# A change to a kernel

A Trainium2 kernel in raw Bass. Each change is traced through the code before it is run; then its result is given, and at the end why.

## The inputs

The reference program's inputs, by name, type and shape:

~~~text
L0_attn_hidden_states: float32 [4, 256, 512]
L0_attn_Wqkv: float32 [512, 544]
L0_attn_Wo: float32 [512, 512]
L0_ffn_router_w: float32 [512, 16]
L0_ffn_router_b: float32 [16]
L0_ffn_router_bias: float32 [16]
L0_ffn_ew1: float32 [16, 512, 128]
L0_ffn_eb1: float32 [16, 128]
L0_ffn_ew2: float32 [16, 512, 128]
L0_ffn_eb2: float32 [16, 128]
L0_ffn_ew3: float32 [16, 128, 512]
L0_ffn_eb3: float32 [16, 512]
L0_ffn_sw1: float32 [512, 256]
L0_ffn_sb1: float32 [256]
L0_ffn_sw2: float32 [512, 256]
L0_ffn_sb2: float32 [256]
L0_ffn_sw3: float32 [256, 512]
L0_ffn_sb3: float32 [512]
~~~

## The kernel

This version passes the check below. Parts that the changes do not touch are left out, as marked.

~~~python
from contextlib import ExitStack
import numpy as np
import concourse.bass as bass
from concourse import mybir
from concourse.alu_op_type import AluOpType as ALU
F32 = mybir.dt.float32
BF16 = mybir.dt.bfloat16
I32 = mybir.dt.int32
U32 = mybir.dt.uint32
ACT = mybir.ActivationFunctionType
AX_X = mybir.AxisListType.X
ds = bass.ds
P = 128
BATCH, SEQ, DIM = 4, 256, 512
TOKENS = BATCH * SEQ
NT = TOKENS // P
KC = DIM // P
E, GROUPS, INTER = 16, 4, 128
SHARED = 256
CHOICES = 2
JOBS = CHOICES * TOKENS // P + E - 1
JOBS_LEAST = CHOICES * TOKENS // P
ROWS_Y = CHOICES * TOKENS
# ... lines 24 to 31 left out
HEADS, HD = 32, 16
QT = SEQ // P
NEG = -1e30
EPS = 1e-5
QPART = (0, 0, 0, 1, 1, 2)
KPART = (0, 1, 2, 0, 1, 0)
STEP = 16
STEPS = P // STEP - 1
SPREAD = len(QPART)
R_REST = SPREAD * HD
R_MAX = R_REST + 6 + QT * STEPS
ROWS = R_MAX + 3
# ... lines 44 to 46 left out
C_ID, C_IOTA, C_PIDX, C_ROW, C_PART, C_END = 0, 128, 256, 257, 273, 275
B_UP, B_ONE, B_ID, B_MASK, B_END = 0, 128, 256, 384, 512
def bf16_parts(a):
    parts, rest = [], a.astype(np.float64)
    for _ in range(3):
# ... lines 52 to 54 left out
        parts.append(part)
        rest = rest - part
    return np.stack(parts)
def shape_constants():
# ... lines 59 to 63 left out
    const_f[:, C_ROW:C_ROW + CHOICES * NT] = (np.arange(CHOICES * NT) * P - ROWS_Y)[None, :]
# ... lines 65 to 72 left out
    slopes = (2.0 ** (-2.0 ** (-(np.log2(HEADS) - 3)))) ** np.arange(1, HEADS + 1, dtype=np.float64)
    slopes = slopes.astype(np.float32).astype(np.float64)
    pos = np.arange(SEQ, dtype=np.float64)
    rows_q = np.concatenate([
        np.broadcast_to(bf16_parts(slopes)[:, :, None], (3, HEADS, SEQ)),
        bf16_parts(-slopes[:, None] * pos[None, :])])
    at = np.arange(SEQ)
    steps = [(t, n) for t in range(QT) for n in range(1, STEPS + 1)]
    step_q = np.stack([np.where((at // P == t) & (at % P // STEP < n), NEG, 0.0) for t, n in steps])
    step_k = np.stack([(at // P == t) & (at % P // STEP == n) for t, n in steps])
    rows_q = np.concatenate([rows_q, np.broadcast_to(step_q[:, None, :], (len(steps), HEADS, SEQ))]).astype(np.float32)
    rows_k = np.concatenate([np.tile(pos, (3, 1)), np.ones((3, SEQ)), step_k, np.ones((3, SEQ))])
    rows_k = np.repeat(rows_k[:, None, :], BATCH, 1).astype(np.float32)
    return {"const_f": const_f, "const_b": const_b, "rows_q": np.ascontiguousarray(rows_q), "rows_k": rows_k}
def build(nc, x_in, wqkv_in, wo_in, rw_in, rb_in, rbias_in, ew1, eb1, ew2, eb2, ew3, eb3,
          sw1, sb1, sw2, sb2, sw3, sb3, const_f, const_b, rows_q, rows_k, out):
    with ExitStack() as ctx:
        def sb(name, shape, dt=F32):
            return ctx.enter_context(nc.sbuf_tensor(name, shape, dt))
        sems = {}
        def sem(name):
            if name not in sems:
                sems[name] = ctx.enter_context(nc.semaphore(name))
            return sems[name]
        xn_dram = nc.dram_tensor("xn_dram", (TOKENS, DIM), F32).ap()
# ... lines 98 to 104 stand in the diff
        w3 = sb("w3", [P, E, DIM])
        turns = sb("turns", [P, KC * (DIM + 2 * HD)])
        sw12 = turns[:, 0:KC * 2 * SHARED].rearrange("p (c f) -> p c f", c=KC)
        wqkv = turns[:].rearrange("p (c f) -> p c f", c=KC)
        turns2 = sb("turns2", [P, KC * DIM])
        sw3s = turns2[:, 0:SHARED // P * DIM].rearrange("p (c d) -> p c d", d=DIM)
        wo = turns2[:].rearrange("p (c d) -> p c d", d=DIM)
        rw = sb("rw", [P, KC, 2 * E])
        cf = sb("cf", [P, C_END])
        cb = sb("cb", [P, B_END], BF16)
        b12x = sb("b12x", [3, (E + 2) * 2 * INTER], BF16)
        e3x = sb("e3x", [GROWS, DIM], BF16)
        rbc = sb("rbc", [P, 2, E])
# ... lines 118 to 123 stand in the diff
        ident = cf[:, C_ID:C_ID + P]
        iota = cf[:, C_IOTA:C_IOTA + P]
        upper = cb[:, B_UP:B_UP + P]
        ones = cb[:, B_ONE:B_ONE + P]
        identb = cb[:, B_ID:B_ID + P]
        mask = cb[:, None, B_MASK:B_MASK + P].to_broadcast([P, 2, P])
        WORDS = 16912
        arena = sb("arena", [P, WORDS])
        used = {"ffn": 0, "att": 0}
        def view(kind, shape, dt=F32, at=None):
            n = int(np.prod(shape[1:]))
            words = n if dt != BF16 else (n + 1) // 2
            if at is None:
                at = used[kind]
                used[kind] += words
                assert used[kind] <= WORDS, (kind, used[kind])
            v = arena[0:shape[0], at:at + words]
            if dt != F32:
                v = v.bitcast(dt)
            if len(shape) == 2:
                return v
            names = "abcd"[:len(shape) - 1]
            return v.rearrange(f"p ({' '.join(names)}) -> p {' '.join(names)}",
                               **{c: s for c, s in zip(names, shape[1:])})
# ... lines 148 to 154 stand in the diff
        gateT = view("ffn", [GROWS, NT, P], BF16)
        early = used["ffn"]
        rowu = view("ffn", [P, JP], U32)
        rowl = view("ffn", [P, LAST], U32)
        listu = view("ffn", [P, JP], U32)
        xg_at = used["ffn"]
        xg = view("ffn", [P, 2, DIM])
        xgT = view("ffn", [P, 2, KC, P])
        onehot_p = view("ffn", [P, CHOICES * NT, P], BF16, at=xg_at)
        onehot_j = view("ffn", [P, CHOICES * NT, 2, JP], BF16, at=xg_at + CHOICES * NT * P // 2)
        jcmp = view("ffn", [1, JP, E], at=xg_at + CHOICES * NT * P // 2 + CHOICES * NT * JP)
# ... lines 166 to 179 left out
        oh = view("ffn", [P, CHOICES, NT, E])
# ... lines 181 to 186 left out
        slot = view("ffn", [P, CHOICES, NT])
        sloti = view("ffn", [P, CHOICES, NT], I32)
        sji = view("ffn", [P, 2, CHOICES * NT], I32)
        sjf = view("ffn", [P, 2, CHOICES * NT])
# ... lines 191 to 194 left out
        qside = view("att", [P, 2, HEADS, SEQ], BF16)
        kT = view("att", [P, BATCH, SEQ], BF16)
        aT_at = used["att"]
        aT0 = view("att", [P, KC, P])
        oT = view("att", [P, SEQ])
        rec = view("att", [P, QT, 4])
        m3 = view("att", [P, HEADS, 3])
        nm = view("att", [P, QT, HEADS])
        mr = view("att", [QT * HEADS, P])
        mp = view("att", [QT * HEADS, 3, P], BF16)
        vv = view("att", [P, BATCH, QT, 32])
        kp = view("att", [HD, 3, SEQ], BF16, at=aT_at)
        kvT = view("att", [2 * HD, SEQ])
# ... lines 208 to 210 left out
        xaT0 = view("att", [P, KC, SEQ])
        aT = (aT0, xaT0.rearrange("p c t -> p (c t)")[:, 0:KC * P].rearrange("p (c q) -> p c q", c=KC))
        pr_at = used["att"]
        pr = view("att", [P, 2, 2, 3 * 2 * P])
        xaT = (xaT0, view("att", [P, KC, SEQ], at=pr_at))
        rb = view("att", [P, 2, SEQ], at=pr_at + KC * SEQ)
        qp = view("att", [P, 3, KC, SEQ], BF16, at=pr_at + 2 * 3 * 2 * P)
        def pr_blocks(par, pair):
            return pr[:, par, pair, :].rearrange("p (n h q) -> p n h q", n=3, h=2)
        ps = ctx.enter_context(nc.psum_tensor("ps", [P, 8, 512], F32))
# ... lines 221 to 225 left out
        PS_ST, PS_S, PS_O, PS_A = 0, 4, 6, 7
        def bc(ap, shape):
            return ap.to_broadcast(shape)
        b12f = hT[0:E + 2, 0, :]
        b12p = ysb[0:E + 2, 0, 0:3 * INTER].bitcast(BF16).rearrange("p (k f) -> p k f", k=3)
        e3f = xgT[0:GROWS, 0].rearrange("p c q -> p (c q)")
        e3t = xgT[0:GROWS, 1].rearrange("p c q -> p (c q)")
# ... lines 233 to 254 stand in the diff
                nc.sync.dma_start(xn_dram[t * P:(t + 1) * P, :], xn[:, t, :]).then_inc(sem("xn_out"), 16)
            if f == 1:
                nc.sync.wait_ge(sem("a_wo"), NT)
                nc.sync.dma_start(sw3s, sw3.rearrange("(c p) d -> p c d", p=P)).then_inc(sem("wo_in"), 16)
            if f == 0:
                for e in range(0, E, EG):
                    for part in range(2):
# ... lines 262 to 266 left out
            outs = nc.sync.to_reg(16 * rest + 32)
            nc.sync.wait_ge(sem(f"y_out{f}_1"), outs)
            nc.sync.wait_ge(sem(f"y_out{f}_0"), outs)
            nc.sync.wait_ge(sem("y_end"), 16 * (f + 1))
            def y_rows(tiles):
                for t in tiles:
                    nc.sync.dma_start(yg[:, t], y_dram.rearrange("(c n) d -> n c d", c=CHOICES)[t * P:(t + 1) * P]).then_inc(sem(f"yg{t}"), 16)
# ... lines 274 to 279 left out
                nc.sync.wait_ge(sem("s_z"), NT)
                nc.sync.dma_start(wo, wo_in.rearrange("(c p) n -> p c n", p=P)).then_inc(sem("wo_in"), 16)
        def att_sp():
            sp = nc.sync
            def outs(b, items=range(len(ITEMS))):
                for n in items:
# ... lines 286 to 292 stand in the diff
                p = b % 2
                for c in range(first // 8, last // 8):
# ... lines 295 to 307 stand in the diff
                rows = [slice(q * HEADS + heads.start, q * HEADS + heads.stop) for q in range(QT)]
                sp.wait_ge(sem("m_parts"), 2 * b + half + 1)
                for q in range(QT):
                    sp.dma_start(m_dram[p, :, rows[q], :].rearrange("k r q -> r k q"), mp[rows[q]]).then_inc(sem("m_out"), 16)
# ... lines 312 to 323 stand in the diff
            outs(3)
            m_rows(0, 1)
            sp.wait_ge(sem("a_k"), BATCH)
            sp.wait_ge(sem("a_q"), KC * BATCH)
            sp.dma_start(sw12[:, :, 0:SHARED], sw1.rearrange("(c p) f -> p c f", p=P)).then_inc(sem("sw_in"), 16)
            sp.dma_start(sw12[:, :, SHARED:], sw2.rearrange("(c p) f -> p c f", p=P)).then_inc(sem("sw_in"), 16)
            for b in range(BATCH):
                if b + 2 < BATCH:
                    q_rows(b + 2, 0, HEADS // 2)
                if b + 1 < BATCH:
                    m_rows(b + 1, 0)
                if b + 2 < BATCH:
                    q_rows(b + 2, HEADS // 2, HEADS)
# ... lines 337 to 339 left out
        def _(sp):
            for n in range(0, NT, 2):
                sp.dma_start(x[:, n:n + 2, :], x_in[n * P:(n + 2) * P, :].rearrange("(t p) d -> p t d", p=P)).then_inc(sem(f"x_in{n // 2}"), 16)
            sp.wait_ge(sem("pool_set"), 1)
            sp.dma_start(rw[:, :, 0:E], rw_in.rearrange("(c p) e -> p c e", p=P)).then_inc(sem("small_in"), 16)
            sp.dma_start(rbc[:, 0, :], rb_in.partition_broadcast(P)).then_inc(sem("small_in"), 16)
            sp.dma_start(rbc[:, 1, :], rbias_in.partition_broadcast(P)).then_inc(sem("small_in"), 16)
            for n in range(len(EPART)):
                sp.dma_start(e3f[n * E:(n + 1) * E, :], eb3).then_inc(sem("e3_in"), 16)
            sp.dma_start(e3f[len(EPART) * E:, :], sb3.partition_broadcast(len(EPART))).then_inc(sem("e3_in"), 16)
            sp.dma_start(b12f[0:E, 0:INTER], eb1).then_inc(sem("bias_in"), 16)
            sp.dma_start(b12f[0:E, INTER:2 * INTER], eb2).then_inc(sem("bias_in"), 16)
            sp.dma_start(b12f[E:E + 1, :], sb1.rearrange("(a d) -> a d", a=1)).then_inc(sem("bias_in"), 16)
            sp.dma_start(b12f[E + 1:E + 2, :], sb2.rearrange("(a d) -> a d", a=1)).then_inc(sem("bias_in"), 16)
            sp.wait_ge(sem("bias_split"), 5)
            sp.dma_start(b12_dram.rearrange("k e f -> e k f"), b12p).then_inc(sem("bias_out"), 16)
            experts_in(sp, 0, 1)
            sp.wait_ge(sem("bias_out"), 16)
            sp.dma_start(b12x[:], b12_dram.rearrange("k e f -> k (e f)")).then_inc(sem("bias_out"), 16)
# ... lines 359 to 361 left out
            for t in range(NT):
                sp.wait_ge(sem("comb"), NT + t + 1)
                sp.dma_start(out[t * P:(t + 1) * P, :], x[:, t, :]).then_inc(sem("stored"), 16)
            sp.wait_ge(sem("stored"), 16 * NT)
# ... lines 366 to 390 left out
        def gate_parts(f):
# ... lines 392 to 397 left out
            def part(n, count=1):
                return gparts[:, :, n * E:(n + count) * E].rearrange("p t (n e) -> p t n e", e=E)
# ... lines 400 to 406 left out
        def ln_rstd(f, n):
            nc.gpsimd.wait_ge(sem("var"), 2 * f + n + 1)
            at = slice(LN[f][n][0], LN[f][n][-1] + 1)
            nc.gpsimd.tensor_tensor(rstd[:, at], varE[:, at], neghalf[:, at], ALU.pow).then_inc(sem("rstd"), 1)
# ... lines 411 to 454 left out
        def att_pool():
            pool = nc.gpsimd
            def parts(b, n):
                c, i = ITEMS[n], len(ITEMS) * b + n
                r, low = (rb[:, i % 2], qp[:, :, c, :]) if c is not None else (rb[0:HD, i % 2], kp)
                pool.wait_ge(sem("rest"), i + 1)
                pool.tensor_copy(low[:, 1, :], r).then_inc(sem("part"), 1)
                pool.wait_ge(sem("part"), i + 1)
# ... lines 463 to 477 stand in the diff
            for b in (2, 3):
                for n in range(len(ITEMS)):
                    parts(b, n)
            def later_zero(n):
                for pair in range(2):
                    pool.wait_ge(sem("exp"), 2 * n + pair + 1)
# ... lines 484 to 486 left out
            for b in range(BATCH):
                for q in range(HEADS // 4):
# ... lines 489 to 502 left out
        def xn_bank(f, t):
            return (PS_XT if f == 0 else PS_S) + t % 2
# ... lines 505 to 507 left out
        def ffn_act(f):
# ... lines 509 to 521 left out
            def shared(first, last):
                for t in range(first, last + 1):
                    if t > first:
                        act.wait_ge(sem("s_ht"), NT * f + t)
                        act.copy(hT[:, (t - 1) % 2, :], ps[:, PS_HT, SHARED * ((t - 1) % 2):SHARED * ((t - 1) % 2 + 1)]).then_inc(sem("s_hT"), 1)
                    if t == 4 and first == 0:
# ... lines 528 to 530 left out
                    if t < last and not (f == 1 and t < EARLY):
# ... lines 532 to 558 left out
        def att_act():
            act = nc.scalar
            def xa_copy(b, tiles):
                if b >= 2:
                    act.wait_ge(sem("a_q"), KC * (b - 1))
                    act.wait_ge(sem("a_k"), b - 1)
                for t in tiles:
                    act.wait_ge(sem("a_xt"), QT * b + t + 1)
                    act.copy(xaT[b % 2][:, :, t * P:(t + 1) * P],
                             ps[:, xa_bank(b, t), :].rearrange("p (c q) -> p c q", c=KC)).then_inc(sem("a_xaT"), 1)
            def item(b, n):
                c = ITEMS[n]
# ... lines 571 to 577 stand in the diff
                else:
                    act.wait_ge(sem("a_q"), KC * b + c + 1)
                    if b >= 1:
                        act.wait_ge(sem(f"q_out{c}"), 16 * b)
                    act.copy(qp[:, 0, c, :], ps[:, PS_ST + c, 0:SEQ]).then_inc(sem("q1"), 1)
            def outputs(n):
                act.wait_ge(sem("pv"), n + 1)
                if n >= 1:
                    act.wait_ge(sem("ot"), n)
                act.copy(oT[:], ps[:, PS_O, 0:SEQ]).then_inc(sem("oT"), 1)
# ... lines 588 to 590 left out
            def exps(n):
                if n == 0:
                    act.wait_ge(sem("a_q"), KC * BATCH)
                    act.wait_ge(sem("a_k"), BATCH)
                    act.wait_ge(sem("parts"), len(ITEMS) * BATCH)
                if n == 1:
                    for c in range(KC):
# ... lines 598 to 605 left out
            for b in range(BATCH):
                for n in range(len(ITEMS)):
# ... lines 608 to 613 left out
            for b in range(BATCH):
                for q in range(HEADS // 4):
# ... lines 616 to 647 left out
        def ln_stats(f, n):
# ... lines 649 to 658 left out
            at = slice(tiles[0], tiles[-1] + 1)
            dve.tensor_scalar(varE[:, at], mv[:, at, 1], EPS, None, ALU.add).then_inc(sem("var"), 1)
        def ln_rows(f, t):
            dve = nc.vector
            dve.wait_ge(sem("rstd"), 2 * f + 1 + [t in tiles for tiles in LN[f]].index(True))
            dve.tensor_scalar(xn[:, t, :], x[:, t, :], mv[:, t, 0:1], rstd[:, t:t + 1],
                              ALU.subtract, ALU.mult).then_inc(sem("xn"), 1)
        def ffn_dve(f):
            dve = nc.vector
            count = [0]
            chain = sem(f"chain{f}")
            def link(ins):
                count[0] += 1
                ins.then_inc(chain, 1)
                dve.wait_ge(chain, count[0])
# ... lines 674 to 727 left out
            def experts():
# ... lines 729 to 735 left out
                dve.tensor_scalar(hv[:], etop[:, :, 0:CHOICES], 0.5, None, ALU.mult)
# ... lines 737 to 744 left out
            def slots(between):
# ... lines 746 to 766 left out
                for c in range(CHOICES):
# ... lines 768 to 776 left out
                n = CHOICES * NT
# ... lines 778 to 791 left out
            def pairs_x(t):
                dve.wait_ge(sem(f"yg{t}"), 16 * (f + 1))
                if t < BIASED:
                    dve.wait_ge(sem("biased"), BIASED * f + t + 1)
                else:
                    dve.wait_ge(sem("s_x"), NT * f + t + 1)
                link(dve.scalar_tensor_tensor(out=x[:, t, :], in0=yg[:, t, 0, :], scalar=hv[:, t, 0:1], in1=x[:, t, :],
                                              op0=ALU.mult, op1=ALU.add))
                dve.scalar_tensor_tensor(out=x[:, t, :], in0=yg[:, t, 1, :], scalar=hv[:, t, 1:2], in1=x[:, t, :],
                                         op0=ALU.mult, op1=ALU.add).then_inc(sem("comb"), 1)
# ... lines 802 to 829 left out
            def rows_out(j, par, first=False):
                dve.wait_ge(sem(f"y{f}"), j + 1)
                if not first:
# ... lines 833 to 845 left out
            rows_out(0, 0, first=True)
            gated(3, 1)
            rows_out(1, 1, first=True)
# ... lines 849 to 858 left out
            if f == 1:
                shared_h(7)
                shared_x(6)
                for t in range(NT - 1):
                    pairs_x(t)
                shared_x(7)
                pairs_x(7)
            return pairs_x, shared_h, shared_x
        chain_a = [0]
        def link_a(ins):
            chain_a[0] += 1
            ins.then_inc(sem("chain_a"), 1)
            nc.vector.wait_ge(sem("chain_a"), chain_a[0])
        def att_stats(b):
            dve = nc.vector
            dve.wait_ge(sem("comb"), 2 * b + 2)
# ... lines 875 to 888 left out
        def att_dve(pairs_x, shared_h, shared_x):
            dve = nc.vector
            link = link_a
            def rest(b, n):
                c, i = ITEMS[n], len(ITEMS) * b + n
                if i >= 2:
                    dve.wait_ge(sem("parts"), i - 1)
                if c is None:
                    dve.wait_ge(sem("kvT"), b + 1)
                    dve.scalar_tensor_tensor(out=rb[0:HD, i % 2], in0=kvT[0:HD, :], scalar=HD ** -0.5, in1=kp[:, 0, :],
                                             op0=ALU.mult, op1=ALU.subtract).then_inc(sem("rest"), 1)
                else:
                    dve.wait_ge(sem("q1"), KC * b + c + 1)
                    dve.tensor_tensor(rb[:, i % 2], ps[:, PS_ST + c, 0:SEQ], qp[:, 0, c, :], ALU.subtract).then_inc(sem("rest"), 1)
            def values(b):
                dve.wait_ge(sem("a_v"), b + 1)
                dve.tensor_copy(vv[:, b, :, 0:HD], ps[:, PS_A, SEQ:SEQ + QT * 2 * HD].rearrange("p (t d) -> p t d", t=QT)[:, :, HD:]).then_inc(sem("v_in"), 1)
            def maxima(b, h, bank):
                dve.wait_ge(sem("s_done"), HEADS * b + h + 1)
                dve.tensor_reduce(m3[:, h:h + 1, :], ps[:, bank, 0:3 * P].rearrange("p (n k) -> p n k", n=3),
                                  AX_X, ALU.max).then_inc(sem("s_max"), 1)
            def maxima_signed(b, half):
                hs = slice(half * HEADS // 2, (half + 1) * HEADS // 2)
                dve.wait_ge(sem("s_max"), HEADS * b + hs.stop)
                link(dve.tensor_tensor(m3[:, hs, 1], m3[:, hs, 1], m3[:, hs, 2], ALU.max))
                dve.tensor_scalar(nm[:, 0, hs], m3[:, hs, 0], -1.0, None, ALU.mult)
                dve.tensor_scalar(nm[:, 1, hs], m3[:, hs, 1], -1.0, None, ALU.mult).then_inc(sem("m_nm"), 1)
            def maxima_parts(b, half):
                n = 2 * b + half
# ... lines 918 to 924 stand in the diff
                dve.tensor_tensor(mp[:, 2, :], mr[:], mp[:, 1, :], ALU.subtract).then_inc(sem("m_parts"), 1)
            def normalise(n):
                b, q = n // 8, n % 8
                o = ps[:, PS_A, 0:QT * P].rearrange("p (t h d) -> p t h d", t=QT, h=4)
                dve.wait_ge(sem("ot"), n + 1)
                dve.reciprocal(rec[:], o[:, :, :, HD]).then_inc(sem("a_rec"), 1)
                dve.wait_ge(sem("a_rec"), n + 1)
                dve.tensor_tensor(attn[b % 2][:, :, q * 4 * HD:(q + 1) * 4 * HD].rearrange("p t (h d) -> p t h d", h=4), o[:, :, :, 0:HD],
                                  bc(rec[:, :, :, None], [P, QT, 4, HD]), ALU.mult).then_inc(sem("normed"), 1)
            def residual(b, t):
                dve.wait_ge(sem("a_wo"), QT * b + t + 1)
                at = QT * b + t
                dve.tensor_tensor(x[:, at, :], ps[:, at_bank(b, t), :], x[:, at, :], ALU.add).then_inc(sem("att_x"), 1)
# ... lines 938 to 941 left out
            pairs_x(0)
            shared_h(7)
            pairs_x(1)
            att_stats(0)
            shared_x(6)
            shared_x(7)
            att_norm(0)
# ... lines 949 to 971 stand in the diff
            rest(1, 3)
# ... lines 973 to 990 stand in the diff
                more = b + 1 < BATCH
                for q in range(HEADS // 4):
                    n = 8 * b + q
                    if q == 0 and b >= 1:
                        maxima_signed(b, 1)
                    if q == 4 and more:
                        maxima_signed(b + 1, 0)
                    if more:
                        maxima(b + 1, 4 * q, PS_S)
                        maxima(b + 1, 4 * q + 1, PS_S + 1)
                    if n >= 2:
                        normalise(n - 2)
                    if more:
                        maxima(b + 1, 4 * q + 2, PS_S)
                        maxima(b + 1, 4 * q + 3, PS_S + 1)
                    if q == 0 and b >= 1:
                        maxima_parts(b, 1)
                    if q == 4 and more:
                        maxima_parts(b + 1, 0)
# ... lines 1010 to 1014 left out
                    if b + 1 == BATCH and q in (2, 3, 4, 5):
                        if q == 2:
                            dve.wait_ge(sem("st_done"), HEADS // 2 * b)
# ... lines 1018 to 1029 left out
        def xn_turn(f, t):
# ... lines 1031 to 1034 left out
            for c in range(KC):
                ins = pe.transpose(ps[:, xn_bank(f, t), c * P:(c + 1) * P], xn[:, t, c * P:(c + 1) * P], ident)
            ins.then_inc(sem("xt"), 1)
        def shared_up(f, t, chunks):
            pe = nc.tensor
            o = ps[:, PS_GU + t % 2, :]
            if 0 in chunks and t >= 2:
                pe.wait_ge(sem("s_h"), NT * f + t - 1)
            for c in chunks:
                pe.matmul(o, xnT[:, t, c, :], sw12[:, c, :], start=(c == 0), stop=False)
            if KC - 1 in chunks:
# ... lines 1046 to 1048 left out
        def ffn_pe(f):
# ... lines 1050 to 1059 left out
            for c in range(KC):
                for j in range(NT // 2):
                    for t in range(2):
                        ins = pe.matmul(ps[32 * j:32 * j + 32, PS_XT, t * P:(t + 1) * P], rw[:, c, :], xnT[:, 2 * j + t, c, :],
                                        start=(c == 0 and t == 0), stop=(c == KC - 1), skip_group_check=True)
            ins.then_inc(sem("lt"), 1)
            def logits():
                pe.wait_ge(sem("lgT"), f + 1)
                for t in range(2):
                    ins = pe.transpose(ps[:, PS_MISC, t * P:(t + 1) * P], lgT[:, t * P:(t + 1) * P], ident)
# ... lines 1070 to 1074 left out
            def shared_turn(t):
# ... lines 1076 to 1078 left out
                for c in range(SHARED // P):
                    ins = pe.transpose(ps[:, PS_HT, (t % 2) * SHARED + c * P:(t % 2) * SHARED + (c + 1) * P],
                                       hh[:, t % 2, c * P:(c + 1) * P], ident)
# ... lines 1082 to 1104 left out
            def listing():
                pe.wait_ge(sem("onehot"), f + 1)
                n = CHOICES * NT
# ... lines 1108 to 1124 left out
            def shared(first, last):
                for t in range(first, last + 1):
                    up = t < last and not (f == 1 and t < EARLY)
                    if up:
                        shared_up(f, t, (0, 1))
                    if t > first:
# ... lines 1131 to 1135 left out
                    if t > first:
                        shared_down(t - 1)
                    if t == 3 and first == 0:
                        ranks()
                        gates()
                    if t == 5 and first == 0:
# ... lines 1142 to 1151 left out
            def turn(j, par, n):
                pe.wait_ge(sem(f"xg{f}_{par}"), n)
                for c in range(KC):
                    ins = pe.transpose(ps[:, PS_XT + par, c * P:(c + 1) * P], xg[:, par, c * P:(c + 1) * P], ident)
# ... lines 1156 to 1158 left out
            def up(j, par, e, before=None):
                pe.wait_ge(sem(f"xgT{f}"), j + 1)
                if before is not None:
# ... lines 1162 to 1164 left out
                for c in range(KC):
                    ins = pe.matmul(o, xgT[:, par, c, :], w12[:, ds(e, 1), c, :], start=False, stop=(c == KC - 1))
                ins.then_inc(sem(f"gu{f}"), 1)
            def h_turn(j, par):
                pe.wait_ge(sem(f"h{f}"), j + 1)
                if not (type(j) is int and j < 1):
                    pe.wait_ge(sem(f"hT{f}"), j)
                pe.transpose(ps[:, PS_HT, P * par:P * par + P], hh[:, par, 0:INTER], ident).then_inc(sem(f"ht{f}"), 1)
            def down(j, par, e, before=None):
                pe.wait_ge(sem(f"hT{f}"), j + 1)
                if before is not None:
# ... lines 1176 to 1215 left out
            shared_up(f, 6, range(KC))
            shared_up(f, 7, range(KC))
# ... lines 1218 to 1223 left out
        def att_pe():
            pe = nc.tensor
            pe.wait_ge(sem("s_x"), NT)
            def xa_turn(b, t):
                pe.wait_ge(sem("a_xn"), QT * b + t + 1)
                if b >= 1:
                    pe.wait_ge(sem("a_xaT"), QT * b + t if b >= 2 else QT)
# ... lines 1231 to 1251 stand in the diff
                    ins = pe.transpose(ps[:, PS_A, SEQ + q * 2 * HD:SEQ + (q + 1) * 2 * HD], kvT[:, q * P:(q + 1) * P], cf[0:2 * HD, C_ID:C_ID + 2 * HD])
                ins.then_inc(sem("a_v"), 1)
            def scores(b, h, bank):
                p = b % 2
                n = HEADS * b + h
                if n >= 2:
                    pe.wait_ge(sem("s_max"), HEADS if b == 1 and h < 2 else n - 1)
                if h % (HEADS // 2) == 0:
                    half = h // (HEADS // 2)
                    if (b, half) != (1, 1):
                        pe.wait_ge(sem(f"q_in{p}{half}"), Q_INS[half] * (b // 2 + 1 if half == 0 or p == 0 else 1))
                o = ps[:, bank, :]
                pe.matmul(o.rearrange("p (n k) -> p n k", k=P)[:, 0:3:2, :], identb, mask, start=True, stop=True)
                pe.matmul(o[:, 0:P], qside[0:R_MAX, p, h, 0:P], kT[0:R_MAX, b, 0:P], start=False, stop=True, skip_group_check=True)
                pe.matmul(o[:, P:3 * P], qside[0:R_MAX, p, h, P:2 * P], kT[0:R_MAX, b, :], start=False, stop=True,
                          skip_group_check=True).then_inc(sem("s_done"), 1)
            def scores_t(b, g):
# ... lines 1269 to 1275 left out
                pe.matmul(ps[:, bank, :].rearrange("p (t h q) -> p h t q", t=QT, h=2), kT[0:ROWS, b, 0:P],
                          qside[0:ROWS, p, 2 * g:2 * g + 2, :].rearrange("r h (t q) -> r h t q", t=QT), start=True, stop=True)
                pe.matmul(ps[:, bank + 1, 0:2 * P], kT[0:ROWS, b, P:2 * P], qside[0:ROWS, p, 2 * g:2 * g + 2, P:2 * P],
                          start=True, stop=True).then_inc(sem("st_done"), 1)
            def weigh(n):
# ... lines 1281 to 1284 left out
                for k in range(QT):
                    for h in range(4):
                        o = ps[32 * h:32 * h + 32, PS_O, k * P:SEQ].rearrange("p (t q) -> p t q", q=P)
# ... lines 1288 to 1290 left out
            def turn_back(n):
                pe.wait_ge(sem("oT"), n + 1)
                if n >= 1:
                    pe.wait_ge(sem("normed"), n)
                for q in range(QT):
                    ins = pe.transpose(ps[:, PS_A, q * P:(q + 1) * P], oT[:, q * P:(q + 1) * P], ident)
# ... lines 1297 to 1303 stand in the diff
                    ins = pe.transpose(ps[:, at_bank(b, t), c * P:(c + 1) * P], attn[b % 2][:, t, c * P:(c + 1) * P], ident)
                ins.then_inc(sem("a_at"), 1)
            def out_product(b, t):
                pe.wait_ge(sem("a_aT"), QT * b + t + 1)
# ... lines 1308 to 1315 stand in the diff
                    scores(0, h, PS_S + 1 + h % 2)
            for t in range(QT):
                xa_turn(0, t)
# ... lines 1319 to 1333 stand in the diff
                        if b + 1 < BATCH:
                            xa_turn(b + 1, 0)
                            if b == 0:
                                xa_turn(b + 1, 1)
                if 1 <= b < BATCH - 1:
                    xa_turn(b + 1, 1)
            pe.wait_ge(sem("v_in"), BATCH)
            max_turn(0, 1)
            pe.wait_ge(sem("rest"), len(ITEMS) * BATCH)
            for b in range(BATCH):
                more = b + 1 < BATCH
                for q in range(HEADS // 4):
                    n = 8 * b + q
                    if (b, q) == (0, 0):
                        pe.wait_ge(sem("rows1_in"), 16)
                    if (b, q) == (1, 1):
                        pe.wait_ge(sem("wo_in"), 16)
                    if more:
                        scores(b + 1, 4 * q, PS_S)
                    scores_t(b, 2 * q)
# ... lines 1354 to 1367 stand in the diff
                    if more:
                        scores(b + 1, 4 * q + 2, PS_S)
                    scores_t(b, 2 * q + 1)
                    if more:
                        scores(b + 1, 4 * q + 3, PS_S + 1)
                    if n == 1:
                        pe.wait_ge(sem("s_max"), HEADS)
# ... lines 1375 to 1390 stand in the diff
            turn_back(last - 1)
            xn_turn(1, 0)
            weigh(last)
            xn_turn(1, 1)
            turn_back(last)
            xn_turn(1, 2)
            xn_turn(1, 3)
            attn_turn(BATCH - 1, 0)
            pe.wait_ge(sem("oT"), last + 1)
# ... lines 1400 to 1406 left out
            for t in range(EARLY):
                shared_up(1, t, range(KC))
# ... lines 1409 to 1417 left out
def kernel(**inputs):
# ... lines 1419 to 1426 left out
    for name, a in named.items():
# ... lines 1428 to 1430 left out
        args.append(nc.dram_tensor(f"in_{name}_dram", a.shape, _mybir.dt.from_np(a.dtype), kind="ExternalInput").ap())
    args.append(nc.dram_tensor("out_0_dram", (TOKENS, DIM), _mybir.dt.float32, kind="ExternalOutput").ap())
    build(nc, *args)
    r = _run(nc, [arrays], core_ids=[0])
    return r.results[0]["out_0_dram"].reshape(BATCH, SEQ, DIM)
~~~

## The check

Each version is built for the chip and then run in the instruction-level simulator with its race detector on. The run must end, and the outputs must be finite and agree with the reference within bounds. A version can fail by a data race, a semaphore race, a deadlock, NaN or inf, wrong values, a read of memory that it has not written, or a refusal by the build. The simulator fills memory that was never written with NaN and refuses most reads of bytes that still belong to an earlier tile.

## Change 1, to the kernel above

~~~diff
--- before.py
+++ after.py
@@ -98,7 +98,7 @@
         y_dram = nc.dram_tensor("y_dram", (ROWS_Y, DIM), F32).ap()
         b12_dram = nc.dram_tensor("b12_dram", (3, E + 2, 2 * INTER), BF16).ap()
         q_dram = nc.dram_tensor("q_dram", (BATCH, 3, DIM, SEQ), BF16).ap()
-        k_dram = nc.dram_tensor("k_dram", (BATCH, 3, HD, SEQ), BF16).ap()
+        k_dram = nc.dram_tensor("k_dram", (BATCH, HD, len(KPART), SEQ), BF16).ap()
         m_dram = nc.dram_tensor("m_dram", (2, 3, QT * HEADS, P), BF16).ap()
         x = sb("x", [P, NT, DIM])
         w12 = sb("w12", [P, E, KC, 2 * INTER])
@@ -118,6 +118,7 @@
         neghalf = sb("neghalf", [P, NT])
         mark = sb("mark", [P, 2])
         st = sb("st", [P, NT, 6])
+        hv = sb("hv", [P, NT, CHOICES])
         mv = sb("mv", [P, NT, 2])
         varE = sb("varE", [P, NT])
         rstd = sb("rstd", [P, NT])
@@ -148,7 +149,6 @@
         xn = view("ffn", [P, NT, DIM])
         yg = view("ffn", [P, NT, CHOICES, DIM], at=0)
         xnT = view("ffn", [P, NT, KC, P])
-        hv = view("ffn", [P, NT, CHOICES])
         sg = view("ffn", [P, 2, SHARED])
         hh = view("ffn", [P, 2, SHARED])
         hT = view("ffn", [P, 2, SHARED])
@@ -233,22 +233,24 @@
         block = ctx.enter_context(nc.Block())
         LN = ((range(0, NT // 2), range(NT // 2, NT)), tuple(range(QT * b, QT * (b + 1)) for b in range(BATCH)))
         ITEMS = (0, 1, None, 2, 3)
-        FIRST_HEADS = ((2, 0, 0), (2, 1, 3), (2, 2, 6), (2, 3, 8), (2, 4, 11), (3, 0, 14), (3, 1, 16), (3, 2, 19), (3, 3, 22), (3, 4, 25))
-        def first_until(b, n):
-            later = [f for bb, nn, f in FIRST_HEADS if (bb, nn) > (b, n)]
-            return later[0] if later else HEADS
+        K_RUNS = ((0, 3), (3, 2), (5, 1))
+        FIRST_COUNTS = ((1, 2),) * 8 + ((2, 2),) * 2
+        def first_heads(b, n):
+            i = len(ITEMS) * (b - 2) + n
+            at = sum(c for counts in FIRST_COUNTS[:i] for c in counts)
+            half = at + FIRST_COUNTS[i][0]
+            return range(at, half), range(half, half + FIRST_COUNTS[i][1])
         def xa_bank(b, t):
             return PS_S + t if b < 2 else PS_S
         def at_bank(b, t):
             return PS_O if b + 1 == BATCH and t == 1 else PS_A
-        Q_INS = (16 * (len(QPART) + len(KPART)), 16 * len(QPART))
+        Q_INS = (16 * (len(QPART) + 1), 16 * len(QPART))
         def experts_in(eng, e, part):
             w = (ew1, ew2)[part]
             eng.dma_start(w12[:, e:e + EG, :, part * INTER:(part + 1) * INTER].rearrange("p e c f -> p (e c) f"),
                           w[e:e + EG].rearrange("e (c p) f -> p (e c) f", p=P)).then_inc(sem("ew_in"), 16)
         def k_rows(eng, b):
-            for r in range(len(KPART)):
-                eng.dma_start(kT[r:R_REST:SPREAD, b], k_dram[b, KPART[r]]).then_inc(sem(f"q_in{b % 2}0"), 16)
+            eng.dma_start(kT[0:R_REST, b], k_dram[b].rearrange("d r t -> (d r) t")).then_inc(sem(f"q_in{b % 2}0"), 16)
         def ffn_sp(f):
             for t in range(NT):
                 nc.sync.wait_ge(sem("xn"), NT * f + t + 1)
@@ -286,7 +288,8 @@
                     c = ITEMS[n]
                     sp.wait_ge(sem("parts"), len(ITEMS) * b + n + 1)
                     if c is None:
-                        sp.dma_start(k_dram[b].rearrange("k d t -> d k t"), kp[:]).then_inc(sem("k_out"), 16)
+                        for at, count in K_RUNS:
+                            sp.dma_start(k_dram[b, :, at:at + count], kp[:, 0:count]).then_inc(sem("k_out"), 16)
                     else:
                         sp.dma_start(q_dram[b, :, c * P:(c + 1) * P, :].rearrange("k p t -> p k t"), qp[:, :, c, :]).then_inc(sem(f"q_out{c}"), 16)
             def q_rows(b, first, last):
@@ -295,13 +298,13 @@
                     sp.wait_ge(sem(f"q_out{c}"), 16 * (b + 1))
                 if b >= 2:
                     sp.wait_ge(sem("st_done"), HEADS // 2 * (b - 2) + last // 2)
-                if first == 0:
-                    sp.wait_ge(sem("k_out"), 16 * (b + 1))
-                    k_rows(sp, b)
                 for r in range(len(QPART)):
                     sp.dma_start(qside[r:R_REST:SPREAD, p, first:last],
                                  q_dram[b, QPART[r], first * HD:last * HD].rearrange("(h d) t -> d h t", d=HD)
                                  ).then_inc(sem(f"q_in{p}{0 if first == 0 else 1}"), 16)
+                if first == 0:
+                    sp.wait_ge(sem("k_out"), 16 * len(K_RUNS) * (b + 1))
+                    k_rows(sp, b)
             def m_rows(b, half):
                 p = b % 2
                 heads = slice(half * HEADS // 2, (half + 1) * HEADS // 2)
@@ -312,12 +315,14 @@
                 sp.wait_ge(sem("m_out"), 32 * (2 * b + half + 1))
                 for q in range(QT):
                     sp.dma_start(qside[R_MAX:ROWS, p, heads, q * P:(q + 1) * P], m_dram[p, :, rows[q], :]).then_inc(sem(f"m_in{half}"), 16)
-            outs(0)
-            sp.wait_ge(sem("comb"), NT)
+            outs(0, (0, 1, 2))
+            sp.wait_ge(sem("comb"), NT // 2)
             q_rows(0, 0, HEADS // 2)
+            outs(0, (3, 4))
             outs(1, (0, 1))
             q_rows(0, HEADS // 2, HEADS)
             outs(1, (2, 3, 4))
+            sp.wait_ge(sem("comb"), NT)
             q_rows(1, 0, HEADS)
             outs(2)
             m_rows(0, 0)
@@ -463,15 +468,18 @@
                 pool.tensor_tensor(low[:, 2, :], r, low[:, 1, :], ALU.subtract).then_inc(sem("parts"), 1)
             att_rstd(0)
             att_rstd(1)
-            for n in range(len(ITEMS)):
+            pool.wait_ge(sem("comb"), NT // 2)
+            pool.dma_start(qside[R_REST:R_MAX, 0], rows_q).then_inc(sem("rows_in"), 16)
+            pool.dma_start(kT[R_REST:ROWS], rows_k).then_inc(sem("rows_in"), 16)
+            for n in range(4):
                 parts(0, n)
-            pool.wait_ge(sem("comb"), NT)
-            pool.dma_start(kT[R_REST:ROWS], rows_k).then_inc(sem("rows_in"), 16)
-            pool.dma_start(qside[R_REST:R_MAX, 0], rows_q).then_inc(sem("rows_in"), 16)
             att_rstd(2)
-            for n in range(3):
+            parts(0, 4)
+            for n in range(2):
                 parts(1, n)
             att_rstd(3)
+            parts(1, 2)
+            pool.wait_ge(sem("comb"), NT)
             for n in range(3, len(ITEMS)):
                 parts(1, n)
             pool.dma_start(qside[R_REST:R_MAX, 1], rows_q).then_inc(sem("rows1_in"), 16)
@@ -571,7 +579,7 @@
                 if c is None:
                     act.wait_ge(sem("a_k"), b + 1)
                     if b >= 1:
-                        act.wait_ge(sem("k_out"), 16 * b)
+                        act.wait_ge(sem("k_out"), 16 * len(K_RUNS) * b)
                         act.wait_ge(sem("a_v"), b)
                     act.mul(kp[:, 0, :], ps[0:HD, PS_A, 0:SEQ], HD ** -0.5)
                     act.copy(kvT[:], ps[0:2 * HD, PS_A, 0:SEQ]).then_inc(sem("kvT"), 1)
@@ -918,7 +926,7 @@
                 dve.wait_ge(sem("m_t"), n + 1)
                 if n >= 1:
                     dve.wait_ge(sem("m_out"), 32 * n)
-                src = ps[0:QT * HEADS, PS_A, 0:P]
+                src = ps[0:QT * HEADS, PS_A, 3 * P:]
                 link(dve.tensor_copy(mp[:, 0, :], src))
                 link(dve.tensor_tensor(mr[:], src, mp[:, 0, :], ALU.subtract))
                 link(dve.tensor_copy(mp[:, 1, :], mr[:]))
@@ -949,23 +957,23 @@
             pairs_x(2)
             pairs_x(3)
             att_stats(1)
-            rest(0, 0)
             link(dve.memset(vv[:], 0.0))
             dve.memset(nm[:], 0.0)
             link(dve.memset(vv[:, :, :, HD:HD + 1], 1.0))
+            rest(0, 0)
             pairs_x(4)
             att_norm(1)
             rest(0, 1)
+            rest(0, 2)
             pairs_x(5)
-            rest(0, 2)
-            pairs_x(6)
             rest(0, 3)
-            pairs_x(7)
             values(0)
             att_stats(2)
             rest(0, 4)
+            pairs_x(6)
             att_norm(2)
             rest(1, 0)
+            pairs_x(7)
             rest(1, 1)
             att_stats(3)
             rest(1, 2)
@@ -973,18 +981,21 @@
             values(1)
             att_norm(3)
             rest(1, 4)
-            def first_maxima(first, last):
-                for h in range(first, last):
-                    maxima(0, h, PS_S + 1 + h % 2)
-            for b, n, first in FIRST_HEADS:
-                if (b, n) == (3, 2):
-                    maxima_parts(0, 0)
-                rest(b, n)
-                first_maxima(first, first_until(b, n))
-                if n == 3:
-                    values(b)
-                if (b, n) == (3, 0):
-                    maxima_signed(0, 0)
+            for b in (2, 3):
+                for n in range(len(ITEMS)):
+                    early_heads, late_heads = first_heads(b, n)
+                    if (b, n) == (3, 2):
+                        maxima_parts(0, 0)
+                    for h in early_heads:
+                        maxima(0, h, PS_S + 1 + h % 2)
+                    maxima(0, late_heads[0], PS_S + 1 + late_heads[0] % 2)
+                    rest(b, n)
+                    for h in late_heads[1:]:
+                        maxima(0, h, PS_S + 1 + h % 2)
+                    if n == 3:
+                        values(b)
+                    if (b, n) == (3, 0):
+                        maxima_signed(0, 0)
             maxima_signed(0, 1)
             maxima_parts(0, 1)
             for b in range(BATCH):
@@ -1231,21 +1242,22 @@
                 for c in range(KC):
                     ins = pe.transpose(ps[:, xa_bank(b, t), c * P:(c + 1) * P], xa[b % 2][:, t, c * P:(c + 1) * P], ident)
                 ins.then_inc(sem("a_xt"), 1)
-            def q_product(b, c):
-                pe.wait_ge(sem("a_xaT"), QT * (b + 1))
-                if b >= 1:
-                    pe.wait_ge(sem("rest"), len(ITEMS) * (b - 1) + ITEMS.index(c) + 1)
-                for k in range(KC):
+            def q_product(b, c, chunks=range(KC)):
+                if 0 in chunks:
+                    pe.wait_ge(sem("a_xaT"), QT * (b + 1))
+                    if b >= 1:
+                        pe.wait_ge(sem("rest"), len(ITEMS) * (b - 1) + ITEMS.index(c) + 1)
+                for k in chunks:
                     ins = pe.matmul(ps[:, PS_ST + c, 0:SEQ], wqkv[:, k, c * P:(c + 1) * P], xaT[b % 2][:, k, :], start=(k == 0), stop=(k == KC - 1))
-                ins.then_inc(sem("a_q"), 1)
-            def kv_product(b):
-                if b >= 1:
+                if KC - 1 in chunks:
+                    ins.then_inc(sem("a_q"), 1)
+            def kv_product(b, chunks=range(KC)):
+                if 0 in chunks and b >= 1:
                     pe.wait_ge(sem("v_in"), b)
-                if b == 3:
-                    pe.wait_ge(sem("m_parts"), 1)
-                for k in range(KC):
+                for k in chunks:
                     ins = pe.matmul(ps[0:2 * HD, PS_A, 0:SEQ], wqkv[:, k, DIM:], xaT[b % 2][:, k, :], start=(k == 0), stop=(k == KC - 1))
-                ins.then_inc(sem("a_k"), 1)
+                if KC - 1 in chunks:
+                    ins.then_inc(sem("a_k"), 1)
             def v_turn(b):
                 pe.wait_ge(sem("kvT"), b + 1)
                 for q in range(QT):
@@ -1297,7 +1309,7 @@
                 ins.then_inc(sem("ot"), 1)
             def max_turn(b, half):
                 pe.wait_ge(sem("m_nm"), 2 * b + half + 1)
-                pe.transpose(ps[0:QT * HEADS, PS_A, 0:P], nm[:].rearrange("p t h -> p (t h)"), ident).then_inc(sem("m_t"), 1)
+                pe.transpose(ps[0:QT * HEADS, PS_A, 3 * P:], nm[:].rearrange("p t h -> p (t h)"), ident).then_inc(sem("m_t"), 1)
             def attn_turn(b, t):
                 pe.wait_ge(sem("normed"), 8 * (b + 1))
                 for c in range(KC):
@@ -1308,8 +1320,8 @@
                 for c in range(KC):
                     ins = pe.matmul(ps[:, at_bank(b, t), :], aT[t][:, c, :], wo[:, c, :], start=(c == 0), stop=(c == KC - 1))
                 ins.then_inc(sem("a_wo"), 1)
-            def first_scores(first, last):
-                for h in range(first, last):
+            def first_scores(heads):
+                for h in heads:
                     if h == 0:
                         pe.wait_ge(sem("a_xaT"), QT * 2)
                         pe.wait_ge(sem("rows_in"), 32)
@@ -1319,15 +1331,16 @@
             pe.wait_ge(sem("wqkv_in"), 16)
             for b in range(BATCH):
                 for n, c in enumerate(ITEMS):
-                    if c is None:
-                        kv_product(b)
+                    product = (lambda chunks: kv_product(b, chunks)) if c is None else (lambda chunks: q_product(b, c, chunks))
+                    if b < 2:
+                        product(range(KC))
                     else:
-                        q_product(b, c)
-                    for bb, nn, first in FIRST_HEADS:
-                        if (bb, nn) == (b, n):
-                            first_scores(first, first_until(b, n))
+                        early_heads, late_heads = first_heads(b, n)
+                        product((0, 1))
+                        first_scores(early_heads)
+                        product((2, 3))
+                        first_scores(late_heads)
                     if (b, n) == (3, 1):
-                        pe.wait_ge(sem("v_in"), 3)
                         max_turn(0, 0)
                     if n == 3:
                         v_turn(b)
@@ -1354,14 +1367,8 @@
                     if more:
                         scores(b + 1, 4 * q + 1, PS_S + 1)
                     if n >= 2:
-                        if (b, q) == (0, 2):
-                            pe.wait_ge(sem("m_parts"), 2)
-                        if b >= 1 and q == 1:
-                            pe.wait_ge(sem("m_parts"), 2 * b + 2)
                         if b >= 1 and q in (3, 4):
                             pe.wait_ge(sem("a_aT"), QT * (b - 1) + q - 2)
-                        if more and q == 5:
-                            pe.wait_ge(sem("m_parts"), 2 * b + 3)
                         if b >= 1 and q in (6, 7):
                             pe.wait_ge(sem("att_x"), QT * (b - 1) + q - 5)
                         turn_back(n - 2)
@@ -1375,16 +1382,16 @@
                     if n >= 1:
                         weigh(n - 1)
                     if q == 0 and b >= 1:
-                        pe.wait_ge(sem("normed"), n - 1)
                         max_turn(b, 1)
                     if b >= 1 and q in (2, 3):
+                        pe.wait_ge(sem("m_parts"), 2 * b + 2)
                         pe.wait_ge(sem("normed"), n - 1)
                         attn_turn(b - 1, q - 2)
                     if q == 4 and more:
-                        if n >= 2:
-                            pe.wait_ge(sem("normed"), n - 1)
                         max_turn(b + 1, 0)
                     if b >= 1 and q in (5, 6):
+                        if more:
+                            pe.wait_ge(sem("m_parts"), 2 * b + 3)
                         pe.wait_ge(sem("normed"), n - 1)
                         out_product(b - 1, q - 5)
             last = 8 * BATCH - 1
~~~

### Trace

1. Hunks in order.
 - `k_dram` becomes (BATCH, 16, 6, SEQ).
 - `hv` moves from an "ffn" view to its own SBUF tensor; later ffn views slide down 16 words.
 - `FIRST_HEADS` becomes `FIRST_COUNTS`; `K_RUNS` is new; `Q_INS[0]` becomes 16*(6+1).
 - `k_rows` is one DMA, and `outs` writes three k DMAs.
 - `q_rows` puts k last; SP waits `comb` at 4, then at 8.
 - Pool issues the row constants after `comb` 4 and reorders `parts` and `att_rstd`.
 - ACT waits `k_out` at 48*b.
 - The maxima transpose moves to PS_A columns 384:512.
 - DVE is reordered, and `first_heads` interleaves heads with items.
 - PE products are chunked; waits on `m_parts`, `normed` and `v_in` leave or move.

2. k layout. Formerly `kT[r:R_REST:SPREAD, b]` received part `KPART[r]`, so partition 6d+r. Now `(d r) t` gives the same partition. `K_RUNS` fills r=0..2 with parts 0,1,2, r=3,4 with 0,1, and r=5 with 0. That equals (0,1,2,0,1,0). All 96 rows are written before the read, and the shapes [16,count,256] agree.

3. k counts. Three DMAs give 48 per batch. `k_out` is waited at 48*(b+1) in `q_rows`, and at 48*b before `act.mul(kp[:, 0, :]`. Could a later batch's increments fill an earlier wait? Batch 1's k DMAs need its parts, which follow ACT's wait for 48. No. `q_in00` collects 6 q DMAs and 1 k DMA: 112, equal to `Q_INS[0]`.

4. Early writes into the arena. `yg` tile t takes words 1024t to 1024t+1024; `qside` parity 0 takes 0 to 4096, tiles 0..3. `comb` at 4 means `pairs_x(3)` is done, so parity 0 is free. Parity 1 takes 4096 to 8192, tiles 4..7; `q_rows(1, 0, HEADS)` and Pool's second `rows_q` DMA follow `comb` at 8. That holds.

5. `kT` takes 8192 to 8704, where `hv` used to begin. `pairs_x(4..7)` still read `hv` after the early kT DMAs, which is why `hv` moved; its new bytes overlap nothing. `sg` (512 words) now sits exactly on `kT`. `shared_h(7)`, whose body is left out, precedes `pairs_x(1)` on DVE, before `comb` 4. The neighbours `hh`, `hT` and `gateT` meet the attention views they met before. Growth is 64 bytes per partition.

6. Deadlock among DVE, Pool and PE. DVE `att_norm(2)` needs `att_rstd(2)`, which Pool issues after `parts(0,3)`; that needs `rest(0,3)`, earlier on DVE. `rest(1,2)` is i=7 and needs `parts` 6, that is `parts(1,0)`, before Pool's `att_rstd(3)`. `rest(1,3)` needs 7, `parts(1,1)`, also before. `att_stats(3)` follows `pairs_x(7)`, so `comb` 8 exists. Pool's `comb` NT wait follows `parts(1,2)`. No cycle appears.

7. First heads. Counts total 8*3+2*4 = 32. For (2,0) PE runs chunks 0,1, head 0, chunks 2,3, heads 1,2. DVE runs maxima 0, maxima 1, `rest`, maxima 2. Head 2 needs `s_max` 1, from head 0. For (3,0) the heads are 15, then 16,17; `maxima_signed(0, 0)` needs 16 heads and has 18. The last item is (2,2): 28,29 then 30,31. The lambdas are called in the iteration that makes them. Split products use banks other than the scores' banks 5 and 6, so no score matmul clears their bits.

8. PS_A by columns. kv uses 0:256, v 256:320, `turn_back` 0:256, the maxima 384:512; `attn_turn` and `out_product` use the whole bank. The whole-bank writers keep waits: `m_parts` 2b+2 at q=2,3 and 2b+3 at q=5,6. By bytes, the moved transpose meets nobody unordered.

9. PS_A by bank. Disjoint columns do not settle it: the Trainium skill's PSUM page says a TensorE write and a VectorE read of one bank and 32-partition quadrant collide even at different addresses, and must be guarded by bank and quadrant. Is there an unordered pair? At (3,1) PE issues `max_turn(0, 0)`, then goes to (3,2): `kv_product(3, (0,1))`, whose only wait is `v_in` at 3. The deleted line is `if b == 3: pe.wait_ge(sem("m_parts"), 1)`. DVE meanwhile, once `m_t` is 1, runs `maxima_parts(0, 0)`, reading `ps[0:64, PS_A, 384:]` twice. The kv product writes partitions 0..31 of bank 7. Nothing printed makes either wait for the other.

10. Is that pair ordered through another semaphore? `v_in` 3 comes from `values(2)` at (2,3), before `maxima_parts(0, 0)` on DVE. `a_xaT` gates only q products. So kv chunk 0 may start as soon as the transpose is issued, just when DVE begins reading. The suspicion stands.

11. More pairs of the kind. At b=1, q=0, n=8: `turn_back(6)` raises `ot` 7, DVE's `normalise(6)` reads PS_A 0:256, and PE goes on to `max_turn(1, 1)`, which formerly waited `normed` at 7. Its remaining wait, `m_nm`, comes from `maxima_signed(1, 1)`, before `normalise` on DVE. `scores(2, 3)` needs only head 1's maximum, also before it. At q=1 `turn_back(7)` waits `oT` 8 and `normed` 7, but no longer `m_parts` 4, while `maxima_parts(1, 1)` follows `normalise(6)`. Unordered again.

12. The removed `v_in` 3 wait before `max_turn(0, 0)` is different. `m_nm` 1 comes from `maxima_signed(0, 0)` at (3,0), behind `values(2)` on DVE's strict FIFO, so that removal changes nothing.

13. Weighing. Data values, counts, layout, early DMAs and progress all close. What remains is PS_A shared by PE writes and DVE reads with no wait, first between `kv_product(3)` and `maxima_parts(0, 0)`, later around `max_turn` and `turn_back`. The check names a PSUM bank conflict as a race. The forecast is a data race at bank 7; the doubt is whether the detector judges by bank or by bytes, since by bytes the new columns are clean.

Verdict before the run: it fails with a data race (chance of passing: 42 in 100).

### Result

The version failed with a data race.

~~~text
PsumBankConflict: PSUM bank conflict (core 0): DVE READ(ps) and the earlier PE WRITE(ps) both use PSUM bank 7, partitions 0-31, and nothing orders them: the earlier instruction is PE instruction #571 and engine DVE is only synchronized with PE instructions through #569.
Prior Instruction I-4340 :  PE Matmult out=[dt.float32@ps_set+3584:[[4096, 32], [1, 256]]] in=[dt.float32@arena_set+13800:[[16912, 128], [1, 256]], dt.float32@turns_set+1056:[[2176, 128], [1, 32]]] start_tensor_calc=False stop_tensor_calc=False tile_size=(128, 32) tile_position=(0, 0) 
Current Instruction I-2407 : DVE TensorCopy wait:S[m_t]>=1 out=[dt.bfloat16@arena_set+19536:[[33824, 64], [1, 128]]] in=[dt.float32@ps_set+3968:[[4096, 64], [1, 128]]]  update:S[chain_a]++1
~~~

## Trying a fix

The pair of steps 9 and 10 is the one reported: PE #571 is the `k=1` matmul of `kv_product(3)`, DVE I-2407 the first copy of `maxima_parts(0, 0)`, both in bank 7. Restore `m_parts` 1 there, the waits before `turn_back` at `q` 1 and 5, and `normed` before both loop `max_turn` calls.

~~~diff
--- before.py
+++ after.py
@@ -1255,4 +1255,6 @@
                 if 0 in chunks and b >= 1:
                     pe.wait_ge(sem("v_in"), b)
+                if 0 in chunks and b == 3:
+                    pe.wait_ge(sem("m_parts"), 1)
                 for k in chunks:
                     ins = pe.matmul(ps[0:2 * HD, PS_A, 0:SEQ], wqkv[:, k, DIM:], xaT[b % 2][:, k, :], start=(k == 0), stop=(k == KC - 1))
@@ -1368,4 +1370,8 @@
                         scores(b + 1, 4 * q + 1, PS_S + 1)
                     if n >= 2:
+                        if b >= 1 and q == 1:
+                            pe.wait_ge(sem("m_parts"), 2 * b + 2)
+                        if more and q == 5:
+                            pe.wait_ge(sem("m_parts"), 2 * b + 3)
                         if b >= 1 and q in (3, 4):
                             pe.wait_ge(sem("a_aT"), QT * (b - 1) + q - 2)
@@ -1383,4 +1389,5 @@
                         weigh(n - 1)
                     if q == 0 and b >= 1:
+                        pe.wait_ge(sem("normed"), n - 1)
                         max_turn(b, 1)
                     if b >= 1 and q in (2, 3):
@@ -1389,4 +1396,5 @@
                         attn_turn(b - 1, q - 2)
                     if q == 4 and more:
+                        pe.wait_ge(sem("normed"), n - 1)
                         max_turn(b + 1, 0)
                     if b >= 1 and q in (5, 6):
~~~

Each restored wait follows the last DVE read of bank 7 before the next PE write. None closes a cycle: `maxima_parts` needs a transpose already issued, and `normed` n-1 needs `turn_back(n-2)`, also issued. The old wait at (0, 2) stays out, because `scores(1, 2)` needs `s_max` 33, which DVE raises after `maxima_parts(0, 1)`. The early arena writes rest partly on left-out lines and could hide a second fault. Chance of passing: 86 in 100.

The patched version passed the check.

The run bears out that the restored order cures the fault, and the check found no second fault in the early arena writes; the patched version was not run on a chip. The patch gives up the overlap of `kv_product(3)` with `maxima_parts(0, 0)` and returns five of the seven deleted waits. The `m_parts` waits at `q` 2, 3 and 5, 6 now add nothing and could go. No wait was tested alone, and the four in the loop are not proven necessary.

## Why change 1 failed

The Trainium skill's PSUM page gives the deciding rule: two engines must be kept apart by bank and 32-partition quadrant, since an overlap raises `PSUM_COLLISION` and corrupts reads even at disjoint columns. Before the change, the `m_parts` wait at `b == 3` in `kv_product` protected these lines. A run of the failing version on a chip could end with that error and wrong data whenever the accesses coincide (not run).

The trace in hindsight. The forecast of a data race was right. Steps 9 and 10 decided it.

Step 5 is false in "meet the attention views they met before": `hh` was at 8720 to 9232 and touched `oT` (from 9216). It now ends at 9216 and does not, which is harmless.

Step 10 is false in "`a_xaT` gates only q products": `xa_turn` and `first_scores` wait on it too, without ordering this pair.

Step 13 is false in "The check names a PSUM bank conflict as a race": the check names a data race and says nothing of banks. Its doubt is settled by the message: the detector judges by bank and partitions, since the columns are disjoint.

The pairs of step 11 are likely faults, not shown by a run of their own, and some waits of `weigh` and `scores_t` are left out. The patched version restores the `normed` and `m_parts` waits there. Step 5 also leaned on the unprinted `shared_h`; the patched version passed with the early writes unchanged.

To carry over. When a change moves a PSUM result to free columns of the same bank and drops waits, check every pair of accesses by two different engines among TensorE, VectorE and ScalarE, reads and writes alike, by bank and 32-partition quadrant, not by columns.
